# Layer 0 output stage (`finish0`): schedule of the ELU exponentials on ScalarE and of the per-chunk LayerNorm on VectorE

A Trainium2 kernel in raw Bass, reviewed for correctness before it was run.

## The reference

~~~python
import numpy as np
import jax
import jax.numpy as jnp
def _softmax(x, axis=-1):
    return jax.nn.softmax(x, axis=axis)
def _gelu(x):
    return jax.nn.gelu(x, approximate=True)
def _silu(x):
    return jax.nn.silu(x)
def _sigmoid(x):
    return jax.nn.sigmoid(x)
def _layernorm(x, axis=-1, eps=1e-05):
    m = jnp.mean(x, axis=axis, keepdims=True)
    v = jnp.var(x, axis=axis, keepdims=True)
    return (x - m) / jnp.sqrt(v + eps)
def _scatter_add(tgt, idx, src, axis=0):
    return tgt.at[idx].add(src)
def _segment_sum(src, seg, n):
    return jax.ops.segment_sum(src, seg, n)
kernel_name = 'mk_adj_preln_d4_adj_r2_356be4'
def setup_inputs(seed: int=0):
    np.random.seed(seed)
    _w = jnp.asarray
    def _rec_inputs():
        import jax
        import jax.numpy as jnp
        _gk = jax.random.key(seed)
        x = -0.0002928 + 1 * jax.random.normal(jax.random.fold_in(_gk, 1), (2048, 512), jnp.float32)
        _a = jax.random.bernoulli(jax.random.fold_in(_gk, 2), 0.00390625, (2048, 2048))
        _af = _a.astype(jnp.float32)
        adj = _af
        return (x, adj)
    x, adj = _rec_inputs()
    def _L0_gnn_setup():
        import jax, jax.numpy as jnp
        import numpy as np
        N = 2048
        D_IN = 512
        H = 16
        DH = D_IN // H
        ALPHA = 0.2
        MASK_VAL = -65500.0
        key = jax.random.key(seed)
        ks = jax.random.split(key, 7)
        x = jax.random.normal(ks[0], (N, D_IN), dtype=jnp.float32)
        adj = jax.random.randint(ks[1], (N, N), 0, 2).astype(jnp.float32)
        s = 1.0 / np.sqrt(D_IN)
        W_seq = jax.random.normal(ks[2], (D_IN, D_IN), dtype=jnp.float32) * s
        a1 = jax.random.normal(ks[3], (DH,), dtype=jnp.float32) / np.sqrt(DH)
        a2 = jax.random.normal(ks[4], (DH,), dtype=jnp.float32) / np.sqrt(DH)
        W_out = jax.random.normal(ks[5], (D_IN, D_IN), dtype=jnp.float32) * s
        b_out = jax.random.normal(ks[6], (D_IN,), dtype=jnp.float32) * 0.01
        return {'x': x, 'adj': adj, 'W_seq': W_seq, 'a1': a1, 'a2': a2, 'W_out': W_out, 'b_out': b_out}
    _L0_gnn_all = _L0_gnn_setup()
    _L0_gnn_in = {k: v for k, v in _L0_gnn_all.items() if k in ('W_seq', 'a1', 'a2', 'W_out', 'b_out')}
    del _L0_gnn_all
    def _L1_gnn_setup():
        import jax, jax.numpy as jnp
        import numpy as np
        ALPHA = 0.2
        NEG = -9000000000000000.0
        N, NFEAT, NHID, NHEADS = (2048, 512, 64, 8)
        EMB = NHID * NHEADS
        key = jax.random.key(seed)
        ks = jax.random.split(key, 16)
        x = jax.random.normal(ks[0], (N, NFEAT), dtype=jnp.float32)
        adj = (jax.random.uniform(ks[1], (N, N)) < 0.01).astype(jnp.float32)
        adj = jnp.maximum(adj, jnp.eye(N, dtype=jnp.float32))
        s = 0.05
        W = jax.random.normal(ks[2], (NHEADS, NFEAT, NHID), dtype=jnp.float32) * s
        a1 = jax.random.normal(ks[3], (NHEADS, NHID), dtype=jnp.float32) * s
        a2 = jax.random.normal(ks[4], (NHEADS, NHID), dtype=jnp.float32) * s
        W1 = jax.random.normal(ks[5], (EMB // 2, EMB), dtype=jnp.float32) * s
        b1 = jnp.zeros((EMB // 2,), dtype=jnp.float32)
        W2 = jax.random.normal(ks[6], (NFEAT // 4, EMB // 2), dtype=jnp.float32) * s
        b2 = jnp.zeros((NFEAT // 4,), dtype=jnp.float32)
        W3 = jax.random.normal(ks[7], (NFEAT // 2, NFEAT // 4), dtype=jnp.float32) * s
        b3 = jnp.zeros((NFEAT // 2,), dtype=jnp.float32)
        W4 = jax.random.normal(ks[8], (NFEAT, NFEAT // 2), dtype=jnp.float32) * s
        b4 = jnp.zeros((NFEAT,), dtype=jnp.float32)
        return {'x': x, 'adj': adj, 'W': W, 'a1': a1, 'a2': a2, 'W1': W1, 'b1': b1, 'W2': W2, 'b2': b2, 'W3': W3, 'b3': b3, 'W4': W4, 'b4': b4}
    _L1_gnn_all = _L1_gnn_setup()
    _L1_gnn_in = {k: v for k, v in _L1_gnn_all.items() if k in ('W', 'a1', 'a2', 'W1', 'b1', 'W2', 'b2', 'W3', 'b3', 'W4', 'b4')}
    del _L1_gnn_all
    def _L2_gnn_setup():
        import jax, jax.numpy as jnp
        import numpy as np
        NBITS = 4
        N_NODES = 4096
        IN_F = 512
        OUT_F = 512
        def _act_quant(x, alpha, b):
            n = float(2 ** b - 1)
            xd = x / alpha
            xc = jnp.minimum(xd, 1.0)
            xq = jnp.round(xc * n) / n
            return xq * alpha
        def _weight_quant(w, alpha, b):
            n = float(2 ** b - 1)
            wd = w / alpha
            wc = jnp.clip(wd, -1.0, 1.0)
            wq = jnp.round(jnp.abs(wc) * n) / n * jnp.sign(wc)
            return wq * alpha
        key = jax.random.key(seed)
        k1, k2, k3 = jax.random.split(key, 3)
        stdv = 1.0 / np.sqrt(OUT_F)
        inp = {'input': jax.random.uniform(k1, (N_NODES, IN_F), dtype=jnp.float32), 'adj': jax.random.uniform(k2, (N_NODES, N_NODES), dtype=jnp.float32), 'adj_scaling_factor': jnp.float32(2.0), 'weight': jax.random.uniform(k3, (IN_F, OUT_F), minval=-stdv, maxval=stdv, dtype=jnp.float32), 'wgt_alpha': jnp.float32(3.0), 'act_alpha': jnp.float32(1.0), 'act_alpha2': jnp.float32(1.0)}
        return inp
    _L2_gnn_all = _L2_gnn_setup()
    _L2_gnn_in = {k: v for k, v in _L2_gnn_all.items() if k in ('adj_scaling_factor', 'weight', 'wgt_alpha', 'act_alpha', 'act_alpha2')}
    del _L2_gnn_all
    def _L3_gnn_setup():
        import jax, jax.numpy as jnp
        import numpy as np
        N = 4096
        D = 512
        def adjacent_mat(adj):
            adj = adj + jnp.eye(adj.shape[0], dtype=adj.dtype)
            deg = jnp.sum(adj, axis=1)
            dinv = jnp.where(deg > 0, deg ** (-0.5), 0.0).astype(adj.dtype)
            return dinv[:, None] * adj * dinv[None, :]
        key = jax.random.key(seed)
        k1, k2 = jax.random.split(key)
        x = jax.random.normal(k1, (N, D), dtype=jnp.float32)
        Coefficient2 = 1e-08 * jnp.ones((N, N), dtype=jnp.float32)
        A = jax.random.uniform(k2, (N, N), dtype=jnp.float32)
        return {'x': x, 'Coefficient2': Coefficient2, 'A': A}
    _L3_gnn_all = _L3_gnn_setup()
    _L3_gnn_in = {k: v for k, v in _L3_gnn_all.items() if k in ()}
    del _L3_gnn_all
    return {'x': x, 'adj': adj, 'L0_gnn_W_seq': _L0_gnn_in['W_seq'], 'L0_gnn_a1': _L0_gnn_in['a1'], 'L0_gnn_a2': _L0_gnn_in['a2'], 'L0_gnn_W_out': _L0_gnn_in['W_out'], 'L0_gnn_b_out': _L0_gnn_in['b_out'], 'L1_gnn_W': _L1_gnn_in['W'], 'L1_gnn_a1': _L1_gnn_in['a1'], 'L1_gnn_a2': _L1_gnn_in['a2'], 'L1_gnn_W1': _L1_gnn_in['W1'], 'L1_gnn_b1': _L1_gnn_in['b1'], 'L1_gnn_W2': _L1_gnn_in['W2'], 'L1_gnn_b2': _L1_gnn_in['b2'], 'L1_gnn_W3': _L1_gnn_in['W3'], 'L1_gnn_b3': _L1_gnn_in['b3'], 'L1_gnn_W4': _L1_gnn_in['W4'], 'L1_gnn_b4': _L1_gnn_in['b4'], 'L2_gnn_adj_scaling_factor': _L2_gnn_in['adj_scaling_factor'], 'L2_gnn_weight': _L2_gnn_in['weight'], 'L2_gnn_wgt_alpha': _L2_gnn_in['wgt_alpha'], 'L2_gnn_act_alpha': _L2_gnn_in['act_alpha'], 'L2_gnn_act_alpha2': _L2_gnn_in['act_alpha2']}
def reference(x, adj, L0_gnn_W_seq, L0_gnn_a1, L0_gnn_a2, L0_gnn_W_out, L0_gnn_b_out, L1_gnn_W, L1_gnn_a1, L1_gnn_a2, L1_gnn_W1, L1_gnn_b1, L1_gnn_W2, L1_gnn_b2, L1_gnn_W3, L1_gnn_b3, L1_gnn_W4, L1_gnn_b4, L2_gnn_adj_scaling_factor, L2_gnn_weight, L2_gnn_wgt_alpha, L2_gnn_act_alpha, L2_gnn_act_alpha2):
    import jax
    import jax.numpy as jnp
    def _L0_gnn_ref(x, adj, W_seq, a1, a2, W_out, b_out):
        import jax, jax.numpy as jnp
        import numpy as np
        N = 2048
        D_IN = 512
        H = 16
        DH = D_IN // H
        ALPHA = 0.2
        MASK_VAL = -65500.0
        seq = (x @ W_seq).reshape(N, H, DH)
        score1 = jnp.einsum('nhd,d->hn', seq, a1)
        score2 = jnp.einsum('nhd,d->hn', seq, a2)
        scores = score1[:, :, None] + score2[:, None, :]
        scores = jax.nn.leaky_relu(scores, negative_slope=ALPHA)
        scores = scores + (1.0 - adj)[None, :, :] * MASK_VAL
        attn = jax.nn.softmax(scores, axis=-1)
        hidden = jnp.einsum('hij,jhd->ihd', attn, seq).reshape(N, D_IN)
        hidden = hidden @ W_out + b_out
        return jax.nn.elu(hidden)
    def _L1_gnn_ref(x, adj, W, a1, a2, W1, b1, W2, b2, W3, b3, W4, b4):
        import jax, jax.numpy as jnp
        import numpy as np
        ALPHA = 0.2
        NEG = -9000000000000000.0
        N, NFEAT, NHID, NHEADS = (2048, 512, 64, 8)
        EMB = NHID * NHEADS
        Wh = jnp.einsum('nf,hfd->hnd', x, W)
        e_src = jnp.einsum('hnd,hd->hn', Wh, a1)
        e_dst = jnp.einsum('hnd,hd->hn', Wh, a2)
        e = jax.nn.leaky_relu(e_src[:, :, None] + e_dst[:, None, :], ALPHA)
        e = jnp.where(adj[None] > 0, e, NEG)
        att = jax.nn.softmax(e, axis=-1)
        h = jnp.einsum('hnm,hmd->hnd', att, Wh)
        h = jax.nn.elu(h)
        enc = jnp.transpose(h, (1, 0, 2)).reshape(x.shape[0], -1)
        out = jax.nn.relu(enc @ W1.T + b1)
        out = jax.nn.relu(out @ W2.T + b2)
        out = jax.nn.relu(out @ W3.T + b3)
        out = out @ W4.T + b4
        return out
    def _L2_gnn_ref(input, adj, adj_scaling_factor, weight, wgt_alpha, act_alpha, act_alpha2):
        import jax, jax.numpy as jnp
        import numpy as np
        NBITS = 4
        N_NODES = 4096
        IN_F = 512
        OUT_F = 512
        def _act_quant(x, alpha, b):
            n = float(2 ** b - 1)
            xd = x / alpha
            xc = jnp.minimum(xd, 1.0)
            xq = jnp.round(xc * n) / n
            return xq * alpha
        def _weight_quant(w, alpha, b):
            n = float(2 ** b - 1)
            wd = w / alpha
            wc = jnp.clip(wd, -1.0, 1.0)
            wq = jnp.round(jnp.abs(wc) * n) / n * jnp.sign(wc)
            return wq * alpha
        bit = NBITS
        wb = bit - 1
        mean = jax.lax.stop_gradient(jnp.mean(weight))
        std = jax.lax.stop_gradient(jnp.std(weight, ddof=1))
        w_norm = (weight - mean) / std
        weight_q = _weight_quant(w_norm, wgt_alpha, wb)
        x = _act_quant(input, act_alpha, bit)
        wgt_delta = wgt_alpha / (2 ** (bit - 1) - 1)
        act_delta = act_alpha / (2 ** bit - 1)
        support = jnp.matmul(x / act_delta, weight_q / wgt_delta)
        support = support * act_delta * wgt_delta
        support = jax.nn.relu(support)
        support_q = _act_quant(support, act_alpha2, bit)
        support_delta = act_alpha2 / (2 ** bit - 1)
        output = jnp.matmul(adj / adj_scaling_factor, support_q / support_delta)
        return output * adj_scaling_factor * support_delta
    def _L3_gnn_ref(x, Coefficient2, A):
        import jax, jax.numpy as jnp
        import numpy as np
        N = 4096
        D = 512
        def adjacent_mat(adj):
            adj = adj + jnp.eye(adj.shape[0], dtype=adj.dtype)
            deg = jnp.sum(adj, axis=1)
            dinv = jnp.where(deg > 0, deg ** (-0.5), 0.0).astype(adj.dtype)
            return dinv[:, None] * adj * dinv[None, :]
        A_c = jax.lax.stop_gradient(A)
        adj = adjacent_mat((A_c + A_c.T) * 0.5)
        y = Coefficient2 @ adj
        y = y @ x
        return y
    h = jnp.maximum(_layernorm(x, axis=-1), 0.0)
    x = x + _L0_gnn_ref(h, adj, L0_gnn_W_seq, L0_gnn_a1, L0_gnn_a2, L0_gnn_W_out, L0_gnn_b_out)
    h = jnp.maximum(_layernorm(x, axis=-1), 0.0)
    x = x + _L1_gnn_ref(h, adj, L1_gnn_W, L1_gnn_a1, L1_gnn_a2, L1_gnn_W1, L1_gnn_b1, L1_gnn_W2, L1_gnn_b2, L1_gnn_W3, L1_gnn_b3, L1_gnn_W4, L1_gnn_b4)
    h = jnp.maximum(_layernorm(x, axis=-1), 0.0)
    x = x + _L2_gnn_ref(h, adj, L2_gnn_adj_scaling_factor, L2_gnn_weight, L2_gnn_wgt_alpha, L2_gnn_act_alpha, L2_gnn_act_alpha2)
    h = jnp.maximum(_layernorm(x, axis=-1), 0.0)
    x = x + _L3_gnn_ref(h, adj, adj)
    return x
_drawn_inputs = setup_inputs
def setup_inputs(seed=0):
    import zlib
    import numpy as np
    out = dict(_drawn_inputs(seed))
    spreads = {'L1_gnn_b1': (0.0, 0.384),
     'L1_gnn_b2': (0.0, 0.278),
     'L1_gnn_b3': (0.0, 0.1),
     'L1_gnn_b4': (0.0, 0.1)}
    factors = {'L0_gnn_b_out': 3.772, 'L1_gnn_a1': 8.0, 'L1_gnn_a2': 5.102}
    for name, (base, spread) in spreads.items():
        noise = np.random.default_rng([zlib.crc32(name.encode()), seed]).standard_normal(out[name].shape)
        drawn = base * np.exp(spread * noise) if base else spread * noise
        out[name] = jnp.asarray(drawn.astype(out[name].dtype))
    for name, factor in factors.items():
        out[name] = (out[name] * factor).astype(out[name].dtype)
    return out
~~~

## The kernel before

This version passed the check below.

Parts that the change does not touch are left out, as marked.

~~~python
from contextlib import ExitStack, contextmanager
import numpy as np
import concourse.bass as bass
from concourse import mybir
ALU = mybir.AluOpType
ACT = mybir.ActivationFunctionType
AXX = mybir.AxisListType.X
dt = mybir.dt
F32, F16, BF16, U8, I8, I32, FP8 = dt.float32, dt.float16, dt.bfloat16, dt.uint8, dt.int8, dt.int32, dt.float8e4
ds = bass.ds
P = 128
N, D = 2048, 512
NT = N // P
KT = D // P
CH = 4
NC = NT // CH
CW = CH * P
BANK = 512
MAGIC = 1.5 * 2.0 ** 23
EDGE = 64.0
VSCALE = 16.0
LO = 2048.0
EPS = 1e-5
SLOPE = 0.2
# ... lines 25 to 46 left out
SEMS = []
# ... lines 48 to 51 left out
def scope(nc, ctx):
    def sb(name, shape, dtype):
        return ctx.enter_context(nc.sbuf_tensor(name, shape, dtype))
    def pb(name, shape, dtype=F32):
        return ctx.enter_context(nc.psum_tensor(name, shape, dtype))
    def sem(name):
        SEMS.append(nc.alloc_semaphore(name))
        return SEMS[-1]
    return sb, pb, sem
def prepare(nc, k):
    H = k.heads[0]
    with ExitStack() as ctx:
# ... lines 64 to 127 left out
        def _(dve):
# ... lines 129 to 163 left out
            for t in range(NT):
# ... lines 165 to 170 left out
                c, s = divmod(t, CH)
                if c + 1 < NC and s < 2:
                    statistics(CH * (c + 1) + 2 * s)
                    statistics(CH * (c + 1) + 2 * s + 1)
                if c + 1 < NC and s == 1:
                    norm(c + 1)
            rows(NT - 1)
# ... lines 178 to 210 left out
        def _(pe):
# ... lines 212 to 222 left out
            def chunk(c):
                for s in range(CH):
# ... lines 225 to 239 left out
                    last.then_inc(a_turned, 1)
                    if isinstance(t, int) and t == 0:
                        pe.wait_ge(folded, 3)
                    if before(t, 1):
# ... lines 244 to 254 left out
CHUNK_LN = 7
# ... lines 256 to 270 left out
def fold(dve, k, i, j, prod):
    H = k.heads[i]
# ... lines 273 to 290 left out
LN_STEPS = 6
def project(nc, k, i):
    H = k.heads[i]
    with ExitStack() as ctx:
# ... lines 295 to 314 left out
        AT = [sb(f"AT_{s}", [P, N], U8) for s in range(CH)]
# ... lines 316 to 338 left out
        def _(act):
            v_taken.fill(act)
            def norm_to(t, b):
                if not (isinstance(t, int) and t < 2):
                    act.wait_ge(t_done, t - 1)
                    passed(act, act_passed)
# ... lines 345 to 349 left out
            def degrees(t, s):
                act.wait_ge(s8_diag, t + 1)
                if not (isinstance(t, int) and t == 0):
                    act.wait_ge(deg_moved, t)
                passed(act, act_passed)
# ... lines 355 to 358 left out
            def chunk(c):
                for s in range(CH):
                    t = CH * c + s
                    if not (isinstance(c, int) and c == NC - 1 and s >= 2):
                        norm_to(t + 2, s % 2)
                    if not (isinstance(c, int) and c == 0 and s == 0):
                        degrees(t - 1, (s - 1) % CH)
                    values(t, s % 2)
# ... lines 367 to 372 left out
        def _(dve):
# ... lines 374 to 385 left out
            def chunk(c, b):
                for s in range(CH):
                    t = 4 * c + s
                    dve.wait_ge(t_done, t + 1)
                    if s == 0 and c >= 2:
                        dve.wait_ge(r_ready, c - 1)
                    dve.tensor_copy(hT[b][:, :, s * P:(s + 1) * P], psT[s % 2][:]).then_inc(hT_taken.sem, 1)
# ... lines 393 to 444 left out
def factors(nc, k, i):
    H = k.heads[i]
    POOL_TILES = 5
    with ExitStack() as ctx:
# ... lines 449 to 455 left out
        if i == 0:
# ... lines 457 to 460 left out
            AT, E = k.AT8[:].bitcast(I32), empty[:].bitcast(I32).unsqueeze(1)
# ... lines 462 to 529 left out
def attend(nc, k, i):
    H = k.heads[i]
    DH = D // H
    W = DH + 1
    U = 2
    HW = N // U
    IT = HW // P
    G = 4
    GT = NT // G
    on_dve = k.on_dve[i]
    LAST = U * H
    with ExitStack() as ctx:
# ... lines 542 to 546 left out
        S = 3 if len(cg) < G else 2
# ... lines 548 to 586 left out
        def _(act):
# ... lines 588 to 592 left out
            def take(n, m, g, u):
                act.wait_ge(rows_done, G * m + g + 1)
                if g == 0 and started(n, 3):
                    act.wait_ge(summed, m - 1)
                act.activation(raw[u][:, 2 * g:2 * g + 2].rearrange("p t s l w -> p t (s l w)"),
                               ps[:, 2 * g:2 * g + 2, 0:4 * W], ACT.Copy).then_inc(out_ps.sem, 1)
            def step(n, j, h, head):
                u = j % U
                for g in range(G):
                    if running(n):
# ... lines 603 to 610 left out
                        last.then_inc(act_cmp, 1)
                    if g < 2 and running(n, 2):
                        take(n, n - 2, g + 2, u)
                    if g >= 2 and running(n, 1):
                        take(n, n - 1, g - 2, 1 - u)
                    if g == 0 and u == 1 and running(n) and h:
                        hi(head + 1, 1 - j // 2)
            out_ps.fill(act)
# ... lines 619 to 621 left out
        def _(dve):
# ... lines 623 to 629 left out
            def step(n, j, h, head):
# ... lines 631 to 645 left out
                if running(n):
                    for g in range(G + 2):
                        if g == 0:
                            dve.wait_ge(a_in[u], 16 * head + 16)
                        if g < G:
# ... lines 651 to 655 left out
                            last.then_inc(dve_cmp, 1)
                        if g == k.inv_at[i] and running(n, 3):
                            invert(n)
                        if 1 <= g <= G:
                            cutting(g - 1)
                        if g == k.lo_at[i] and u == 1 and h:
                            lo(head + 1, 1 - j // 2)
                        if g >= 2:
                            complement(g - 2)
                elif running(n, 3):
                    invert(n)
                if running(n, 2) and not k.merge_on_pool[i]:
                    out_ps.over(dve, G * (n - 2) + G - 1)
                    r = raw[u][:].rearrange("p t s l w -> p (t s) l w")
# ... lines 670 to 679 left out
        def _(pool):
# ... lines 681 to 686 left out
                    last = pool.tensor_copy(vf[:, :, s, DH:W], col)
                last.then_inc(v_scaled, 1)
            def rest(h, b):
                pool.wait_ge(v_hi, h + 1)
                pool.tensor_tensor(vf[:], vf[:], pair[b][:, :, 0:S:S - 1, 0, :], ALU.subtract).then_inc(v_rest, 1)
            def step(n, j, h, head):
                u = j % U
                v = 1 - u
                if running(n, 3):
                    prev = head - 1 - v
                    r = raw[v]
                    if k.merge_on_pool[i]:
                        q = r[:].rearrange("p t s l w -> p (t s) l w")
                        out_ps.over(pool, G * (n - 3) + G - 1)
                        passed(pool, pool_passed)
                        pool.tensor_scalar(q[:, :, 1, :], q[:, :, 1, :], 1.0 / LO, None, ALU.mult).then_inc(low_scaled, 1)
                        pool.wait_ge(low_scaled, n - 2)
                        pool.tensor_tensor(q[:, :, 0, :], q[:, :, 0, :], q[:, :, 1, :], ALU.add).then_inc(merged, 1)
                    pool.wait_ge(merged, n - 2)
                    for s in range(2):
                        last = pool.tensor_tensor(r[:, :, s, 0, :], r[:, :, s, 0, :],
                                                  k.rc[:, s, v * IT:(v + 1) * IT, ds(prev, 1)].to_broadcast([P, IT, W]), ALU.mult)
                    last.then_inc(scaled, 1)
                    pool.wait_ge(scaled, n - 2)
                    pool.tensor_tensor(tot[:], r[:, :, 0, 0, :], r[:, :, 1, 0, :], ALU.add).then_inc(summed, 1)
                if u == 1 and running(n) and h:
                    rest(head + 1, 1 - j // 2)
                for g in k.on_pool[i]:
                    if running(n):
                        sl = slice(g * GT, (g + 1) * GT)
                        q = cg.index(g) * GT
                        pool.wait_ge(cut, G * n + g + 1)
                        pool.tensor_tensor(pos[u][:].bitcast(I32)[:, q:q + GT],
                                           k.AT8[:].bitcast(I32)[:, sl, u * HW // 4:(u + 1) * HW // 4],
                                           neg[u][:].bitcast(I32)[:, sl], ALU.add).then_inc(pos_pool, 1)
                if running(n, 3):
                    pool.wait_ge(inverted, n - 2)
                    pool.tensor_tensor(k.V[:, v * IT:(v + 1) * IT, ds((head - 1 - v) * DH, DH)], tot[:, :, 0:DH],
                                       inv[:].to_broadcast([P, IT, DH]), ALU.mult).then_inc(stored, 1)
                if u == 0 and running(n) and h:
                    scale(head + 1)
            scale(0)
            rest(0, 0)
            run(pool, step, H)
        @block.tensor
        def _(pe):
            with every(pe, 0, H, 2) as h0:
                for j in range(4):
                    u, b, h = j % U, j // U, h0 + j // U
                    n = 2 * h0 + j
                    pe.wait_ge(v_hi, h + 1)
                    pe.wait_ge(v_made if S == 3 else v_lo, h + 1)
                    for t in range(IT):
                        if t % 2 == 0:
                            out_ps.free(pe, G * n + t // 2)
                            passed(pe, pe_passed)
                        for c in range(NT):
                            g = c // GT
                            if t == 0 and c % GT == 0:
                                pe.wait_ge(cut, G * n + g + 1)
                                for done, groups in ((pos_dve, k.comp_dve[i]), (pos_pool, k.on_pool[i])):
                                    if g in groups:
                                        pe.wait_ge(done, len(groups) * n + groups.index(g) + 1)
                                passed(pe, pe_passed)
                            whole = g not in cg
                            if whole:
                                m = k.AT8[:, c, u * HW + t * P:u * HW + (t + 1) * P]
                            else:
                                m = pos[u][:, cg.index(g) * GT + c % GT, t * P:(t + 1) * P]
                            pe.matmul(ps[:, t, 0:2 * W], m.bitcast(FP8), pair[b][:, c, 0].rearrange("p l w -> p (l w)"),
                                      start=(c == 0), stop=(c == NT - 1), skip_group_check=True)
                            width = 2 if whole else 1
                            last = pe.matmul(ps[:, t, 2 * W * (2 - width):4 * W], neg[u][:, c, t * P:(t + 1) * P].bitcast(FP8),
                                             pair[b][:, c, S - width:S].rearrange("p s l w -> p (s l w)"),
                                             start=False, stop=(c == NT - 1), skip_group_check=True)
                            if t == IT - 1 and c % GT == GT - 1 and g < G - 1:
                                last.then_inc(group_used, 1)
                        if t % 2:
                            last.then_inc(rows_done, 1)
def run(eng, step, H):
    for n in range(4):
        step(n, n, True, n // 2)
    with every(eng, 2, H - 2, 2) as h0:
        for j in range(4):
            step(2 * h0 + j, j, True, h0 + j // 2)
    for n in range(2 * H - 4, 2 * H + 3):
        step(n, n % 4, n // 2 + 1 < H, n // 2)
def finish0(nc, k):
    with ExitStack() as ctx:
        sb, pb, sem = scope(nc, ctx)
        w = sb("wout", [P, KT, D], F32)
        bias = sb("bout", [P, D], F32)
        o = [sb(f"o0_{s}", [P, D], F32) for s in range(2)]
        oT = [sb(f"o0T_{s}", [P, KT, P], F32) for s in range(2)]
        z = [sb(f"z0_{s}", [P, D], F32) for s in range(2)]
        e = [sb(f"e0_{s}", [P, D], F32) for s in range(2)]
        psT = [pb(f"o_psT{s}", [P, KT, P]) for s in range(2)]
        psO = [pb(f"o_psO{s}", [P, D]) for s in range(2)]
        w_in, x_out = sem("o_w_in"), sem("o_x_out")
        x_in = [sem(f"o_x_in{c}") for c in range(NC)]
        o_copied, t_done, p_done, z_made, m_made, x_made, st_made = (
            sem(f"o_{n}") for n in ("copied", "turned", "product", "z", "m", "x", "stats"))
        r_made = sem("o_r")
        av = sb("av1", [P, 2, D], F32)
        prod = [sb(f"prod1_{j}", [P, KT, D], F32) for j in range(2)]
        w1_in, multiplied, stats_in, ln, sd_made = (sem(f"o_{n}") for n in ("w1_in", "multiplied", "stats_in", "ln", "sd"))
        wt = sb("wt", [P, KT, D], F32)
        sq = sb("wt_squares", [P, KT * D], BF16)
        st = sb("wstat", [P, 8], F32)
        psW = pb("w_ps", [P, 2])
        w2_in, wsum, wsq, wtot, wsteps, wroot = (sem(n) for n in ("w2_in", "w_sums", "w_squares", "w_totals", "w_steps", "w_root"))
        wflat = wt[:].rearrange("p k n -> p (k n)")
        oT_taken, e_taken = Ring(sem("o_T_taken"), 2), Ring(sem("o_e_taken"), 2)
        block = ctx.enter_context(nc.Block())
        @block.sync
        def _(sp):
            sp.dma_start(w[:], k.w_out.rearrange("(k p) n -> p k n", p=P)).then_inc(w_in, 16)
            sp.dma_start(bias[:], k.b_out.unsqueeze(0).to_broadcast([P, D])).then_inc(w_in, 16)
            for c in range(NC):
                sp.dma_start(k.X[:, CH * c:CH * c + CH, :], k.x[CW * c:CW * c + CW, :].rearrange("(t p) n -> p t n", p=P)).then_inc(x_in[c], 16)
            sp.dma_start(k.w1[:], k.w[1].rearrange("(k p) n -> p k n", p=P)).then_inc(w1_in, 16)
            for j in range(2):
                sp.dma_start(av[:, j, :], k.a[1][j].unsqueeze(0).to_broadcast([P, D])).then_inc(w1_in, 16)
            sp.dma_start(wt[:], k.w2.rearrange("(k p) n -> p k n", p=P)).then_inc(w2_in, 16)
            with sp.Fori(0, NC) as c:
                sp.wait_ge(x_made, 4 * c + 4)
                sp.dma_start(k.x1_dram[ds(CW * c, CW), :].rearrange("(t p) n -> p t n", p=P),
                             k.X[:, ds(4 * c, 4), :]).then_inc(x_out, 16)
            sp.wait_ge(x_out, 16 * NC)
        @block.gpsimd
        def _(pool):
            def tile(c, s, first):
                t = 4 * c + s
                if not (first and s < 2):
                    pool.wait_ge(t_done, t - 1)
                pool.tensor_copy(o[s % 2][:], k.V[:, ds(t, 1), :].rearrange("p t n -> p (t n)")).then_inc(o_copied, 1)
            for s in range(CH):
                tile(0, s, True)
            pool.wait_ge(w1_in, 48)
            for j in range(2):
                pool.tensor_tensor(prod[j][:], k.w1[:], av[:, j, :].unsqueeze(1).to_broadcast([P, KT, D]), ALU.mult).then_inc(multiplied, 1)
                for s in range(CH):
                    tile(j + 1, s, False)
            for s in range(CH):
                tile(3, s, False)
        @block.tensor
        def _(pe):
            pe.wait_ge(w_in, 32)
            def turn(c, s):
                t = 4 * c + s
                pe.wait_ge(o_copied, t + 1)
                oT_taken.free(pe, t)
                for f in range(KT):
                    last = pe.transpose(psT[s % 2][:, f, :], o[s % 2][:, f * P:(f + 1) * P], k.ident[:])
                last.then_inc(t_done, 1)
            def product(c, s):
                t = 4 * c + s
                oT_taken.over(pe, t)
                z_free(pe, c, s)
                for f in range(KT):
                    last = pe.matmul(psO[s % 2][:], oT[s % 2][:, f, :], w[:, f, :], start=(f == 0), stop=(f == KT - 1))
                last.then_inc(p_done, 1)
            def z_free(pe, c, s):
                if not (isinstance(c, int) and s < 2):
                    pe.wait_ge(z_made, 4 * c + (s - 1))
            def chunk(c):
                turn(c, 0)
                for s in range(CH):
                    if s + 1 < CH:
                        turn(c, s + 1)
                    product(c, s)
            for c in range(NC):
                chunk(c)
                if c in (0, 1):
                    pe.wait_ge(wsum if c == 0 else wsq, 1)
                    pe.matmul(psW[:, c:c + 1], k.ones[:], st[:, 2 * c:2 * c + 1], start=True, stop=True).then_inc(wtot, 1)
        @block.scalar
        def _(act):
            oT_taken.fill(act)
            e_taken.fill(act)
            def expo(c, s):
                t = 4 * c + s
                act.wait_ge(m_made, t + 1)
                act.activation(e[s % 2][:], e[s % 2][:], ACT.Exp).then_inc(e_taken.sem, 1)
            def chunk(c, first):
                for s in range(CH):
                    t = 4 * c + s
                    act.wait_ge(t_done, t + 1)
                    if not (first and s < 2):
                        act.wait_ge(p_done, t - 1)
                    act.activation(oT[s % 2][:], psT[s % 2][:], ACT.Copy).then_inc(oT_taken.sem, 1)
                    if s:
                        expo(c, s - 1)
                    if c and s == 3:
                        root(c - 1)
                    if (c, s) == (1, 3):
                        act.wait_ge(wsteps, 2)
                        act.activation(sq[:], wflat, ACT.Square, accum_out=st[:, 2:3]).then_inc(wsq, 1)
                    if (c, s) == (2, 2):
                        act.wait_ge(wsteps, 3)
                        act.activation(st[:, 4:5], st[:, 3:4], ACT.Sqrt).then_inc(wroot, 1)
                expo(c, CH - 1)
            def root(c):
                cs = slice(CH * c, CH * c + CH)
                act.wait_ge(ln, CHUNK_LN * c + 1)
                act.activation(k.sd[:, cs], k.rv[:, cs], ACT.Sqrt).then_inc(sd_made, 1)
            for c in range(NC):
                chunk(c, c == 0)
            root(NC - 1)
        @block.vector
        def _(dve):
            dve.wait_ge(w_in, 32)
            def tile(c, s, first):
                t = 4 * c + s
                x = k.X[:, ds(t, 1), :].rearrange("p t n -> p (t n)")
                dve.wait_ge(p_done, t + 1)
                dve.tensor_tensor(z[s % 2][:], psO[s % 2][:], bias[:], ALU.add).then_inc(z_made, 1)
                dve.wait_ge(z_made, t + 1)
                dve.tensor_scalar(e[s % 2][:], z[s % 2][:], 0.0, None, ALU.min).then_inc(m_made, 1)
                e_taken.over(dve, t)
                dve.scalar_tensor_tensor(z[s % 2][:], z[s % 2][:], 0.0, e[s % 2][:], ALU.max, ALU.add).then_inc(r_made, 1)
                dve.wait_ge(r_made, t + 1)
                if s == 0:
                    dve.wait_ge(x_in[c], 16)
                dve.scalar_tensor_tensor(x, z[s % 2][:], -1.0, x, ALU.add, ALU.add).then_inc(x_made, 1)
                dve.wait_ge(x_made, t + 1)
                dve.bn_stats(k.bn6[:, ds(t, 1), :].rearrange("p t n -> p (t n)"), x).then_inc(st_made, 1)
            def norm(c):
                chunk_norm(dve, k, c, st_made, stats_in, Chain(dve, ln, CHUNK_LN * c), sd_made)
            quantise = Chain(dve, wsteps)
            def weight_sum():
                dve.wait_ge(w2_in, 16)
                dve.tensor_reduce(st[:, 0:1], wflat, AXX, ALU.add).then_inc(wsum, 1)
            def weight_centred():
                dve.wait_ge(wtot, 1)
                quantise(dve.tensor_scalar(st[:, 1:2], psW[:, 0:1], 1.0 / (D * D), None, ALU.mult))
                quantise(dve.tensor_scalar(wflat, wflat, st[:, 1:2], None, ALU.subtract))
            def weight_variance():
                dve.wait_ge(wtot, 2)
                quantise(dve.tensor_scalar(st[:, 3:4], psW[:, 1:2], 1.0 / (D * D - 1), None, ALU.mult))
            def weight_scaled():
                dve.wait_ge(wroot, 1)
                quantise(dve.reciprocal(st[:, 5:6], st[:, 4:5]))
                quantise(dve.reciprocal(st[:, 6:7], k.scal[:, 1:2]))
                quantise(dve.tensor_scalar(wflat, wflat, st[:, 5:6], st[:, 6:7], ALU.mult, ALU.mult))
                quantise(dve.tensor_scalar(wflat, wflat, 1.0, -1.0, ALU.min, ALU.max))
            def weight_rounded():
                quantise(dve.tensor_scalar(wflat, wflat, 7.0, MAGIC, ALU.mult, ALU.add))
                quantise(dve.tensor_scalar(k.wq[:].rearrange("p k n -> p (k n)"), wflat, -MAGIC, None, ALU.add))
            weight = {(0, 1): weight_sum, (1, 0): weight_centred, (2, 0): weight_variance,
                      (2, 3): weight_scaled, (3, 0): weight_rounded}
            for c in range(NC):
                for s in range(CH):
                    tile(c, s, c == 0)
                    if c and s == 2:
                        norm(c - 1)
                    if (c, s) in weight:
                        weight[c, s]()
                if c < 2:
                    dve.wait_ge(multiplied, c + 1)
                    fold(dve, k, 1, c, prod[c])
            norm(NC - 1)
def aggregate(dve, k, st_made):
    dve.wait_ge(st_made, NT)
    for t in range(NT):
        dve.bn_aggr(k.mv[:, t, :], k.bn6[:, t, :])
def finish1(nc, k):
    with ExitStack() as ctx:
        sb, pb, sem = scope(nc, ctx)
        w1 = sb("m_w1", [P, 4, 256], F32)
        w2 = sb("w2", [P, 2, P], F32)
        w3 = sb("w3", [P, 256], F32)
        w4 = sb("w4", [P, 2, D], F32)
        b1, b2, b3 = sb("b1", [P, 2], F32), sb("b2", [P, 1], F32), sb("b3", [P, 2], F32)
        b4 = sb("b4", [P, D], F32)
        st = [sb(f"m_st{s}", [P, D], F32) for s in range(2)]
        e = [sb(f"m_e{s}", [P, D], F32) for s in range(2)]
        en = [sb(f"m_en{s}", [P, D], F32) for s in range(2)]
        eT = [sb(f"m_eT{b}", [P, KT, CW], F32) for b in range(2)]
        o1 = sb("m_o1", [P, 2, CW], F32)
        o2 = sb("m_o2", [P, CW], F32)
        o3 = sb("m_o3", [P, 2, CW], F32)
        z = sb("m_z", [P, D], F32)
        psT = [pb(f"m_psT{s}", [P, KT, P]) for s in range(2)]
        psM = [pb(f"m_psM{s}", [P, CW]) for s in range(2)]
        psO = [pb(f"m_psO{s}", [P, D]) for s in range(CH)]
        w_in, x_in, st_made, x_made = sem("m_w_in"), sem("m_x_in"), sem("m_stats"), sem("m_x")
        steps, e_made, en_made, t_done = sem("m_steps"), sem("m_exp"), sem("m_enc"), sem("m_turned")
        layer, relu, p_done, z_made = sem("m_layer"), sem("m_relu"), sem("m_product"), sem("m_z")
        eT_made, at8_in = sem("m_eT_made"), sem("m_at8_in")
        block = ctx.enter_context(nc.Block())
        RELUS = 5
        STEPS = 3
        @block.sync
        def _(sp):
            for dst, src in ((w1[:], k.m_w1.rearrange("(k p) n -> p k n", p=P)), (w2[:], k.m_w2.rearrange("(k p) n -> p k n", p=P)),
                             (w3[:], k.m_w3), (w4[:], k.m_w4.rearrange("(k p) n -> p k n", p=P)), (b1[:], k.m_b1),
                             (b2[:], k.m_b2), (b3[:], k.m_b3), (b4[:], k.m_b4.unsqueeze(0).to_broadcast([P, D]))):
                sp.dma_start(dst, src).then_inc(w_in, 16)
            sp.dma_start(k.X[:], k.x1_dram[:].rearrange("(t p) n -> p t n", p=P)).then_inc(x_in, 16)
            sp.dma_start(k.AT8[:], k.at8_dram).then_inc(at8_in, 16)
            sp.wait_ge(at8_in, 16)
        @block.vector
        def _(dve):
            def exponent(t):
                did = Chain(dve, steps, STEPS * t)
                a, q = st[t % 2][:], e[t % 2][:]
                if t >= 2:
                    dve.wait_ge(en_made, t - 1)
                did(dve.tensor_scalar(a, k.V[:, t, :], k.ecol[:, NT + t:NT + t + 1], None, ALU.mult))
                did(dve.scalar_tensor_tensor(a, k.meanV[:], k.ecol[:, t:t + 1], a, ALU.mult, ALU.add))
                did(dve.tensor_scalar(q, a, 0.0, None, ALU.min))
            def encode(t):
                dve.wait_ge(e_made, t + 1)
                if t >= 2:
                    dve.wait_ge(t_done, t - 1)
                dve.scalar_tensor_tensor(en[t % 2][:], st[t % 2][:], 0.0, e[t % 2][:], ALU.max, ALU.add).then_inc(en_made, 1)
            def out(t):
                x = k.X[:, t, :]
                dve.wait_ge(p_done, t + 1)
                dve.tensor_tensor(z[:], psO[t % CH][:], b4[:], ALU.add).then_inc(z_made, 1)
                dve.wait_ge(z_made, t + 1)
                dve.tensor_tensor(x, x, z[:], ALU.add).then_inc(x_made, 1)
                dve.wait_ge(x_made, t + 1)
                dve.bn_stats(k.bn6[:, t, :], x).then_inc(st_made, 1)
            for c in range(NC + 2):
                if c == 2:
                    dve.wait_ge(w_in, 128)
                    dve.wait_ge(x_in, 16)
                for s in range(CH + 1):
                    t = CH * c + s
                    if c < NC and s < CH:
                        exponent(t)
                    if c < NC and s:
                        encode(t - 1)
                    if c >= 2 and s:
                        out(t - 1 - 2 * CH)
            aggregate(dve, k, st_made)
        @block.scalar
        def _(act):
            def expo(t):
                act.wait_ge(steps, STEPS * (t + 1))
                act.activation(e[t % 2][:], e[t % 2][:], ACT.Exp).then_inc(e_made, 1)
            def turned(t):
                s = t % CH
                act.wait_ge(t_done, t + 1)
                act.activation(eT[t // CH % 2][:, :, s * P:(s + 1) * P], psT[s % 2][:], ACT.Copy, bias=-1.0).then_inc(eT_made, 1)
            def relus(c, rs):
                for r in rs:
                    dst, bias = ((o1[:, 0, :], b1[:, 0:1]), (o1[:, 1, :], b1[:, 1:2]), (o2[:], b2[:]),
                                 (o3[:, 0, :], b3[:, 0:1]), (o3[:, 1, :], b3[:, 1:2]))[r]
                    act.wait_ge(layer, RELUS * c + r + 1)
                    act.activation(dst, psM[(r + 1) % 2][:] if r > 1 else psM[r][:], ACT.Relu, bias=bias).then_inc(relu, 1)
            for c in range(-1, NC):
                t = CH * (c + 1)
                following = c + 1 < NC
                if following:
                    expo(t)
                    expo(t + 1)
                for rs, s in (((0, 1), 0), ((2,), 1), ((3, 4), 2)):
                    if c == 0 and s == 0:
                        act.wait_ge(w_in, 128)
                    if c >= 0:
                        relus(c, rs)
                    if following:
                        turned(t + s)
                        if s < 2:
                            expo(t + s + 2)
                if following:
                    turned(t + 3)
        @block.tensor
        def _(pe):
            def turn(t):
                if t >= NT:
                    return
                pe.wait_ge(en_made, t + 1)
                if t >= 2:
                    pe.wait_ge(eT_made, t - 1)
                for f in range(KT):
                    last = pe.transpose(psT[t % 2][:, f, :], en[t % 2][:, f * P:(f + 1) * P], k.ident[:])
                last.then_inc(t_done, 1)
            for t in range(CH):
                turn(t)
            pe.wait_ge(w_in, 128)
            for c in range(NC):
                pe.wait_ge(eT_made, CH * c + CH)
                if c:
                    pe.wait_ge(relu, RELUS * c)
                for r in range(2):
                    for f in range(4):
                        last = pe.matmul(psM[r][:], w1[:, f, r * P:(r + 1) * P], eT[c % 2][:, f, :], start=(f == 0), stop=(f == 3))
                    last.then_inc(layer, 1)
                turn(CH * c + CH)
                pe.wait_ge(relu, RELUS * c + 2)
                for f in range(2):
                    last = pe.matmul(psM[1][:], w2[:, f, :], o1[:, f, :], start=(f == 0), stop=(f == 1))
                last.then_inc(layer, 1)
                turn(CH * c + CH + 1)
                pe.wait_ge(relu, RELUS * c + 3)
                for r in range(2):
                    pe.matmul(psM[r][:], w3[:, r * P:(r + 1) * P], o2[:], start=True, stop=True).then_inc(layer, 1)
                turn(CH * c + CH + 2)
                pe.wait_ge(relu, RELUS * c + 5)
                for s in range(CH):
                    t = CH * c + s
                    if c:
                        pe.wait_ge(z_made, t - 3)
                    for f in range(2):
                        last = pe.matmul(psO[s][:], o3[:, f, s * P:(s + 1) * P], w4[:, f, :], start=(f == 0), stop=(f == 1))
                    last.then_inc(p_done, 1)
                turn(CH * c + CH + 3)
def support(nc, k):
    AHEAD = 2
    with ExitStack() as ctx:
        sb, pb, sem = scope(nc, ctx)
        h = [sb(f"q_h{s}", [P, D], F32) for s in range(CH)]
        xq = [sb(f"q_x{s}", [P, D], BF16) for s in range(CH)]
        qT = [sb(f"q_T{s}", [P, KT, P], BF16) for s in range(2)]
        y = [sb(f"q_y{s}", [P, D], F32) for s in range(2)]
        psT = [pb(f"q_psT{s}", [P, KT, 2 * P], BF16) for s in range(2)]
        psS = [pb(f"q_psS{s}", [P, D]) for s in range(2)]
        s_var, s_sd, s_ln, s_sc = sem("q_var"), sem("q_sd"), sem("q_ln"), sem("q_scalars")
        h_ready, h_capped, h_rounded, x_ready, t_done, s_done, y_made, y_steps, q_made = (
            sem(f"q_{n}") for n in ("h", "h_capped", "h_rounded", "x", "turned", "support", "y", "y_steps", "made"))
        qT_made, pool_passed, act_passed = sem("q_T_made"), sem("q_pool_passed"), sem("q_act_passed")
        block = ctx.enter_context(nc.Block())
        def chunks(eng, chunk):
            chunk(0)
            with eng.Fori(1, NC - 1) as c:
                chunk(c)
            chunk(NC - 1)
        def exists(t):
            return not isinstance(t, int) or t < NT
        def before(t, lag):
            return not isinstance(t, int) or t >= lag
# ... lines 1122 to 1223 left out
ZS = 1024.0
YS = 32.0
def propagate(nc, k):
    with ExitStack() as ctx:
        sb, pb, sem = scope(nc, ctx)
        S8 = sb("S8", [P, NT, N], U8)
        Z = k.V[:].bitcast(F16).rearrange("p t (m n) -> p t m n", m=2)
        Y = sb("Y", [P, NT, 2, D], F16)
# ... lines 1232 to 1241 left out
        LNS = CHUNK_LN + 1
# ... lines 1243 to 1253 left out
        def _(pool):
            def columns(r, t, s, src, first):
                if not (first and s < 2):
                    pool.wait_ge(p_done, NT * r + t - 1)
                pool.tensor_copy(col[s % 2][:].bitcast(I32), src[:].bitcast(I32)[:, :, ds(t * 32, 32)]).then_inc(c_made, 1)
# ... lines 1259 to 1272 left out
        def _(pe):
            def product(r, t, s, bank, moving, halves, fresh=False):
# ... lines 1275 to 1278 left out
                for c in range(NT):
                    for m in range(halves):
                        last = pe.matmul(ps[:, bank, :], col[s % 2][:, c, :].bitcast(FP8), moving(c, m),
                                         start=(c == 0 and m == 0), stop=(c == NT - 1 and m == halves - 1))
                last.then_inc(p_done, 1)
            for t in range(8):
# ... lines 1285 to 1362 left out
INPUTS = ["x", "adj", "W0", "a0_0", "a0_1", "w_out", "b_out", "W1", "a1_0", "a1_1", "m_w1", "m_b1", "m_w2", "m_b2",
          "m_w3", "m_b3", "m_w4", "m_b4", "s_adj", "w2", "s_wgt", "s_act", "s_act2"]
def program(nc, args, out):
# ... lines 1366 to 1375 left out
    HM = max(k.heads)
# ... lines 1377 to 1381 left out
    k.a8_dram = nc.dram_tensor("a8_dram", [N, N], U8, kind="Internal").ap()
    k.at8_dram = nc.dram_tensor("at8_dram", [P, NT, N], U8, kind="Internal").ap()
    k.s8_dram = nc.dram_tensor("s8_dram", [N, N], U8, kind="Internal").ap()
    k.x1_dram = nc.dram_tensor("x1_dram", [N, D], F32, kind="Internal").ap()
    k.a_dram = nc.dram_tensor("a_dram", [HM, N], F32, kind="Internal").ap()
# ... lines 1387 to 1425 left out
def kernel(**inputs):
# ... lines 1427 to 1430 left out
    lay = {
        "x": g["x"], "adj": g["adj"], "W0": g["L0_gnn_W_seq"],
        "a0_0": np.tile(g["L0_gnn_a1"], H0), "a0_1": np.tile(g["L0_gnn_a2"], H0),
# ... lines 1434 to 1443 left out
    for n in INPUTS:
        a = np.ascontiguousarray(lay[n])
        arrays[f"in_{n}"] = a
        args[n] = nc.dram_tensor(f"in_{n}", a.shape, mybir.dt.from_np(a.dtype), kind="ExternalInput").ap()
    out = nc.dram_tensor("out_0", (N, D), F32, kind="ExternalOutput").ap()
# ... lines 1449 to 1451 left out
~~~

## The change

The change lets ScalarE run further ahead in `finish0`. The exponential of tile t is now issued after the PSUM copy of tile t+2 instead of t+1, and it no longer drains at the end of each chunk, so transposes and products of the next chunk can start while VectorE finishes the current one. The last two exponentials are issued after the loop. LayerNorm of the previous chunk moves one tile earlier on VectorE, so that ScalarE's square root still finds its input in time.

~~~diff
--- before.py
+++ after.py
@@ -863,10 +863,10 @@
         @block.scalar
         def _(act):
             oT_taken.fill(act)
             e_taken.fill(act)
-            def expo(c, s):
-                t = 4 * c + s
+            def expo(t):
+                s = t % CH
                 act.wait_ge(m_made, t + 1)
                 act.activation(e[s % 2][:], e[s % 2][:], ACT.Exp).then_inc(e_taken.sem, 1)
             def chunk(c, first):
                 for s in range(CH):
@@ -874,25 +874,26 @@
                     act.wait_ge(t_done, t + 1)
                     if not (first and s < 2):
                         act.wait_ge(p_done, t - 1)
                     act.activation(oT[s % 2][:], psT[s % 2][:], ACT.Copy).then_inc(oT_taken.sem, 1)
-                    if s:
-                        expo(c, s - 1)
+                    if t >= 2:
+                        expo(t - 2)
                     if c and s == 3:
                         root(c - 1)
                     if (c, s) == (1, 3):
                         act.wait_ge(wsteps, 2)
                         act.activation(sq[:], wflat, ACT.Square, accum_out=st[:, 2:3]).then_inc(wsq, 1)
                     if (c, s) == (2, 2):
                         act.wait_ge(wsteps, 3)
                         act.activation(st[:, 4:5], st[:, 3:4], ACT.Sqrt).then_inc(wroot, 1)
-                expo(c, CH - 1)
             def root(c):
                 cs = slice(CH * c, CH * c + CH)
                 act.wait_ge(ln, CHUNK_LN * c + 1)
                 act.activation(k.sd[:, cs], k.rv[:, cs], ACT.Sqrt).then_inc(sd_made, 1)
             for c in range(NC):
                 chunk(c, c == 0)
+            for t in range(NT - 2, NT):
+                expo(t)
             root(NC - 1)
         @block.vector
         def _(dve):
             dve.wait_ge(w_in, 32)
@@ -937,9 +938,9 @@
                       (2, 3): weight_scaled, (3, 0): weight_rounded}
             for c in range(NC):
                 for s in range(CH):
                     tile(c, s, c == 0)
-                    if c and s == 2:
+                    if c and s == 1:
                         norm(c - 1)
                     if (c, s) in weight:
                         weight[c, s]()
                 if c < 2:
~~~

## The check

The check is the build for the chip, then a run in the instruction-level simulator with its race detector on. The run must end, and the outputs must be finite and agree with the reference within bounds. The ways it can end:

A. it passes
B. a data race: two accesses to the same memory (SBUF, PSUM or DRAM) that nothing orders, a PSUM bank conflict among them
C. a semaphore race: a wait that different increments can meet, or an increment or clear that is not ordered with a wait and can change what the wait sees
D. deadlock or hang: instructions wait on each other for ever, whether the build finds the cycle, the simulator stops, or the run times out
E. NaN or inf turns up in an output or on the way
F. wrong values: finite, but they differ from the reference by more than the check allows
G. a read of memory that was never written or still holds another tile's data, or an access out of bounds
H. the build refuses the kernel: no space, an operand or instruction that the hardware rules do not allow, or a check of the builder such as low-precision accumulation
I. the chip stops the program with an error

## The review, before the run

**Deadlock, since the lag grew.** DVE's `tile(t)` blocks in `e_taken.over(dve, t)` until `expo(t)`, which now follows `copy(t+2)` on ACT. That copy needs `t_done >= t+3` and `p_done >= t+1`. PE issues `turn(t+2)` and `product(t)` without needing DVE to finish tile t, including across the chunk boundary.

`root(c-1)` sits in ACT slot (c,3), after `expo(4c+1)`. It waits on the first `ln` step of `norm(c-1)`, which now follows `tile(4c+1)`. That tile needs only `expo(4c+1)`, so there is no cycle. With the old `s == 2` there would have been one, because `expo(4c+2)` comes after `root(c-1)`.

The other waits also resolve:
- `wsteps >= 2` at (1,3) follows tile 4, and `expo(4)` is in slot (1,2).
- `wsteps >= 3` at (2,2) follows tile 8, and `expo(8)` comes just before it in the same slot.
- `wsum` follows tile 1, and `expo(1)` is in slot (0,3).
- - `multiplied` comes from Pool before the tiles that follow the matching `fold`.

**Counts.** The loop issues `expo(0)` to `expo(13)` and the tail issues 14 and 15, so there are 16 increments of `e_taken.sem` in order. The four roots and the `sd_made` increments are unchanged. Safe.

**`e`, `z`, `oT`, `psT`.**
- `e[t%2]` is rewritten by DVE only after tile t-2 consumed its exponential.
- `z` is used by DVE alone.
- `oT[t%2]` is guarded by `act.wait_ge(p_done, t - 1)`.
- `psT[t%2]` is guarded by `oT_taken.free(pe, t)`.

All are safe.

**LayerNorm input.** `norm(c-1)` needs `bn_stats` of tiles up to 4c-1, all earlier on DVE. Safe at `s == 1`.

**`psO`, the two product banks.** `product(t)` overwrites `psO[t%2]`, which DVE reads in `dve.tensor_tensor(z[s % 2][:], psO[s % 2][:], bias[:], ALU.add)` for tile t-2. The guard is `z_free`:

`if not (isinstance(c, int) and s < 2): pe.wait_ge(z_made, 4 * c + (s - 1))`

Here `c` comes from `for c in range(NC)`, so it is always a Python int. The wait is therefore skipped for `s < 2` in every chunk, not just the first. Tiles 4, 5, 8, 9, 12 and 13 have no direct wait on `z_made`.

Before the change ACT supplied the missing order. `chunk(c)` ended with `expo(c, CH - 1)`, which waits `m_made >= 4c+4`. Only then did ACT issue the copy that the next chunk's first product awaits through `oT_taken.over(pe, t)`. All four `z` reads of the old chunk were complete by then.

After the change, take `product(4)` into `psO[0]` and list what PE has observed of DVE:
- `z_made >= 2`, from `product(3)`.
- `wsum >= 1`, signalled after tile 1.
- `copy(4)`, which follows `expo(1)` on ACT, so `m_made >= 2`. Its own waits, `t_done >= 5` and `p_done >= 3`, are both PE increments.
- Pool's `o_copied`, which carries nothing from DVE.

None of these covers the `z` read of tile 2, which needs `z_made >= 3`. `expo(2)`, which would have carried it, is now issued after `copy(4)`. PE may write `psO[0]` while DVE still reads it.

The same holds for `product(5)` against tile 3, since only `expo(2)` precedes `copy(5)`. It holds for `product(8)` against tile 6: `wsq` and `root(0)` reach DVE only as far as tile 5 and the first step of `norm(0)`.

`product(12)` against tile 10 is the tightest. DVE is still finishing `norm(1)` after `root(1)` while ACT goes straight to `copy(12)`, and no weight wait holds PE at that boundary. The Trainium skill's PSUM page says a TensorE write and a VectorE read of one bank and quadrant at once is a collision and must be guarded by semaphore. Even if timing keeps some pairs apart, no semaphore orders them, and the race detector checks for that.

**Numerics.** Arithmetic, shapes and dtypes are unchanged.

The least trusted place is `z_free` at the first two tiles of chunks 1 to 3.

A 5%, B 87%, C 1%, D 4%, E 0.5%, F 1.5%, G 0.5%, H 0.3%, I 0.2%

Forecast: B

## The result

The version failed with a data race.

~~~text
PsumBankConflict: PSUM bank conflict (core 0): PE WRITE(o_psO0) and the earlier DVE READ(o_psO0) both use PSUM bank 2, partitions 0-31, and nothing orders them: the earlier instruction is DVE instruction #645 and engine PE is only synchronized with DVE instructions through #644. Two engines may not access one 2048-byte PSUM bank within the same 32-partition quadrant at the same time, reads included and whether or not their bytes overlap (here partitions 0-127 on DVE and 0-127 on PE): the bank is one single-ported RAM per partition and the hardware does not arbitrate. On trn2 the NEFF runs to completion and NRT reports TRAINIUM_NC_ERROR_TYPE_PSUM_COLLISION (NRT_EXEC_COMPLETED_WITH_ERR, code 1004), a colliding read can return corrupted data and a colliding Activation or DVE write is mostly dropped; measured for every pairing of a PE write, an Activation read or write and a DVE read or write in one block, clean across quadrants and across banks. Order the two with a semaphore wait, or put them on different banks. (neuron-cc's scheduler fences such pairs, in a pass concourse does not run; Tile serializes the accesses to each PSUM bank.)
Prior Instruction I-4281 : DVE TensorTensor wait:S[o_product]>=3 out=[dt.float32@z0_0_set:[[512, 128], [1, 512]]] in=[dt.float32@o_psO0_set:[[512, 128], [1, 512]], dt.float32@bout_set:[[512, 128], [1, 512]]] op=AluOpType.add  update:S[o_z]++1
Current Instruction I-4033 :  PE Matmult wait:S[o_T_taken]>=7 out=[dt.float32@o_psO0_set:[[512, 128], [1, 512]]] in=[dt.float32@wout_set:[[2048, 128], [1, 512]], dt.float32@o0T_0_set:[[512, 128], [1, 128]]] start_tensor_calc=True stop_tensor_calc=False tile_size=(128, 128) tile_position=(0, 0) 
~~~

## The repair

A later version passed the same check. Against the failing version:

~~~diff
--- before.py
+++ after.py
@@ -841,19 +841,19 @@
                 last.then_inc(t_done, 1)
             def product(c, s):
                 t = 4 * c + s
                 oT_taken.over(pe, t)
                 z_free(pe, c, s)
                 for f in range(KT):
                     last = pe.matmul(psO[s % 2][:], oT[s % 2][:, f, :], w[:, f, :], start=(f == 0), stop=(f == KT - 1))
                 last.then_inc(p_done, 1)
             def z_free(pe, c, s):
-                if not (isinstance(c, int) and s < 2):
+                if 4 * c + s >= 2:
                     pe.wait_ge(z_made, 4 * c + (s - 1))
             def chunk(c):
                 turn(c, 0)
                 for s in range(CH):
                     if s + 1 < CH:
                         turn(c, s + 1)
                     product(c, s)
             for c in range(NC):
                 chunk(c)
~~~

## Why

**The fault.** `product(c, s)` writes bank `psO[s % 2]`. VectorE reads that bank in `dve.tensor_tensor(z[s % 2][:], psO[s % 2][:], bias[:], ALU.add).then_inc(z_made, 1)`. The only wait in the PE code meant for this reuse is in `z_free`:

`if not (isinstance(c, int) and s < 2):`

PE runs `for c in range(NC): chunk(c)`, so `c` is always a Python int. The wait is skipped for `s < 2` in every chunk: tiles 4, 5, 8, 9, 12 and 13, as well as 0 and 1, where nothing earlier needs protecting. This hole was already in the version that passed.

**What covered it before.** ScalarE's `chunk(c)` ended with `expo(c, CH - 1)`, which waits for `m_made >= 4c + 4`. On VectorE each `m_made` increment follows the add that reads `psO`. The next copy into `oT` came after that `expo` on ScalarE, and PE waits for the copy in `oT_taken.over(pe, t)`. PE therefore learned indirectly that all four reads of the old chunk were done.

**What the change removed.** The chunk-end `expo` is gone and the lag is now two tiles. `copy(4)` follows `expo(1)`, so ScalarE's own waits on VectorE before it reach only `m_made >= 2`.

**The message, counted out.**
- The prior instruction waits `S[o_product]>=3`. With `dve.wait_ge(p_done, t + 1)` that is tile 2's add, reading `psO[0]`.
- The current instruction is an opening matmul into `o_psO0` that waits `S[o_T_taken]>=7`. It fits `product(4)` if `fill` adds the ring's two slots, so that `over` waits for t + 3. `product(6)` is excluded, since its `z_free` waits `z_made >= 5`, which covers tile 2.
- Before `product(4)`, PE has seen `z_made >= 2` in `product(3)` and `wsum >= 1` at the end of chunk 0.
- On VectorE, `weight_sum` runs after tile 1, and the next compute instruction in the code is tile 2's add. That matches "only synchronized with DVE instructions through #644" and a conflicting read at #645.

**The repair.** The single changed line, `if 4 * c + s >= 2:`, makes the existing wait `z_made >= t - 1` apply to every tile from 2 on. At t = 4 it demands `z_made >= 3`, which is tile 2's add, the read named by the tool. Tiles 0 and 1 stay exempt. This is a cure: the wait sits on the semaphore raised by the very instruction that reads the bank. The later version passed, so the six added waits also cause no hang.

**Lines not at fault.** `expo(t)` with its `s = t % CH`, the two exponentials after the loop, and `norm` at `s == 1` all stay in the passing version. The new `norm` position serves another purpose. VectorE code at `s == 2` would place `tile(c, 2)` before `norm(c - 1)`. ScalarE code places `root(c - 1)` in slot (c, 3), before `expo(4c + 2)`. The tile would wait for that `expo`, and `root` would wait for that `norm` (not run).

**Not settled.** The tool names one pair. The other five unguarded tiles follow from counting the code only. The definition of `Ring` is left out, so the reading of the value 7 rests on the elimination above. Nothing shown measures whether the accesses overlap in time.

## On a chip

It could do harm: the PSUM page of the Trainium skill says the hardware neither stalls nor arbitrates when TensorE writes a bank and quadrant that VectorE is reading, that the run ends with status 1004, and that colliding reads mostly get wrong data. If PE overwrote the bank before the read began, tile 2's sum would simply be lost, which follows from the code. Whether the two meet in time on a chip is not shown.

## The review in hindsight

The review was right in letter and in cause. The deciding step was reading the guard against its caller: "so it is always a Python int. The wait is therefore skipped for `s < 2` in every chunk". It then asked what had ordered those tiles until now, found the chunk-end `expo(c, CH - 1)`, and listed everything PE had observed of VectorE before `product(4)`. The latest VectorE instruction that list covers is the one that raises `wsum`, just before tile 2's add, and the tool's pair of numbers agrees with it.

One remark has no support. Calling `product(12)` against tile 10 "the tightest" is a guess about timing that nothing in the code measures. The checker asks only for an order, and it reported a pair that fits `product(4)` and tile 2, which the review had worked out first.

## What to carry to other kernels

When a change delays or removes a wait on one engine, list which other engines relied on it indirectly: an order that ran through a third engine can disappear without any line near the buffer changing. For each PSUM bank that is reused with no barrier between, find a semaphore raised by the instruction that reads it or by a later compute instruction of the same engine, and check that the writer waits for the right count of it, directly or through a chain of waits, or that an explicit drain in such a chain covers the read, at every trip that reuses the bank, chunk boundaries included. Evaluate "first trip" guards with the values the caller really passes; `isinstance(c, int)` does not mark the first trip in a loop over a Python `range`.
